# A change to a kernel

A Trainium2 kernel in raw Bass for eight cores. Each change is traced through the code before it is run; then its result is given, and at the end why.

## The inputs

From the reference program:

~~~python
kernel_name = 'mk_seq_postln_d1_jaxref_1024_cbb286'
def setup_inputs(seed: int = 0):
    np.random.seed(seed)
    _w = jnp.asarray
    def _L0_attn_setup():
        import jax, jax.numpy as jnp
        import numpy as np
        D_IN, W_POS = (1024, 128)
        POS2_, POS3_, SCR4_ = (144, 272, 403)
        B, S = (4, 4096)
        def _make_params():
            w_q = np.zeros((W_POS + 1, D_IN), dtype=np.float32)
            b_q = -np.ones(W_POS + 1, dtype=np.float32)
            for k in range(W_POS):
                w_q[k, POS3_ + k] = 2.0
            b_q[W_POS] = 1.0
            w_k = np.zeros((W_POS + 1, D_IN), dtype=np.float32)
            b_k = -np.ones(W_POS + 1, dtype=np.float32)
            for k in range(W_POS):
                w_k[k, POS2_ + k] = 2.0
            b_k[W_POS] = 0.0
            w_v = np.zeros((D_IN, D_IN), dtype=np.float32)
            b_v = np.zeros(D_IN, dtype=np.float32)
            b_v[SCR4_] = 1.0
            k_0 = np.zeros(W_POS + 1, dtype=np.float32)
            k_0[W_POS] = float(W_POS - 1)
            v_0 = np.zeros(D_IN, dtype=np.float32)
            return {k: jnp.asarray(v) for k, v in dict(w_q=w_q, b_q=b_q, w_k=w_k, b_k=b_k, w_v=w_v, b_v=b_v, k_0=k_0, v_0=v_0).items()}
        key = jax.random.key(seed)
        inp = {'x': jax.random.normal(key, (B, S, D_IN), dtype=jnp.float32)}
        inp.update(_make_params())
        return inp
    _L0_attn_in = _L0_attn_setup()
    def _L0_ffn_setup():
        import jax, jax.numpy as jnp
        import numpy as np
        ALPHA = 1.0
        key = jax.random.key(seed)
        ks = jax.random.split(key, 7)
        B, S, IN, OUT = (8, 8192, 1024, 1024)
        RANK, DDIM, UDIM = (4, 100, 50)
        return {'hidden_states': jax.random.normal(ks[0], (B, S, IN), dtype=jnp.float32), 'W': jax.random.normal(ks[1], (OUT, IN), dtype=jnp.float32) * 0.02, 'b': jax.random.normal(ks[2], (OUT,), dtype=jnp.float32) * 0.02, 'lora_down': jax.random.normal(ks[3], (RANK, DDIM), dtype=jnp.float32) * 0.1, 'lora_up': jax.random.normal(ks[4], (UDIM, RANK), dtype=jnp.float32) * 0.1, 'down_aux': jax.random.normal(ks[5], (DDIM, IN), dtype=jnp.float32) * 0.03, 'up_aux': jax.random.normal(ks[6], (OUT, UDIM), dtype=jnp.float32) * 0.03}
    _L0_ffn_in = _L0_ffn_setup()
    _d = {
        "L0_attn_x": _L0_attn_in["x"],
        "L0_attn_w_q": _L0_attn_in["w_q"],
        "L0_attn_b_q": _L0_attn_in["b_q"],
        "L0_attn_w_k": _L0_attn_in["w_k"],
        "L0_attn_b_k": _L0_attn_in["b_k"],
        "L0_attn_w_v": _L0_attn_in["w_v"],
        "L0_attn_b_v": _L0_attn_in["b_v"],
        "L0_attn_k_0": _L0_attn_in["k_0"],
        "L0_attn_v_0": _L0_attn_in["v_0"],
        "L0_ffn_W": _L0_ffn_in["W"],
        "L0_ffn_b": _L0_ffn_in["b"],
        "L0_ffn_lora_down": _L0_ffn_in["lora_down"],
        "L0_ffn_lora_up": _L0_ffn_in["lora_up"],
        "L0_ffn_down_aux": _L0_ffn_in["down_aux"],
        "L0_ffn_up_aux": _L0_ffn_in["up_aux"],
    }
    _x0 = _d["L0_attn_x"]
    _d["L0_attn_x"] = jax.random.normal(jax.random.fold_in(jax.random.key(seed), 1), (8, 2048, 1024), dtype=_x0.dtype)
    del _x0
    return _d
~~~

## The kernel

This version passes the check below. Parts that the changes do not touch are left out, as marked.

~~~python
# ... lines 1 to 5 stand in the diff
F32 = mybir.dt.float32
BF16 = mybir.dt.bfloat16
AX = mybir.AxisListType.X
OP = mybir.AluOpType
AF = mybir.ActivationFunctionType
S = 2048
D = 1024
NT = 16
ND = 8
EPS = 1e-5
WQ = 288
NS = 8
NWARM = 18
NFILL = 4
VU = ([(t, 0) for t in range(8)] + [(t, 1) for t in range(8)]
      + [(t, n) for t in range(8, NT) for n in range(2)])
VBANK = [u % 8 for u in range(16)] + [4 + u % 4 for u in range(8)] + [4 + u % 2 for u in range(8)]
VPREV = [max([p for p in range(u) if VBANK[p] == VBANK[u]], default=-1) for u in range(32)]
def build_nc():
    nc = bass.Bass("TRN2", target_bir_lowering=False)
    x_d = nc.dram_tensor("x", [S, D], F32, kind="ExternalInput")
    xP_d = nc.dram_tensor("xP", [16, 128, 1024], F32, kind="ExternalInput")
    wqkP_d = nc.dram_tensor("wqkP", [2, 128, 4 * WQ], F32, kind="ExternalInput")
# ... lines 29 to 45 stand in the diff
    def region(nbytes):
        off = top[0]
        top[0] += (nbytes + 31) // 32 * 32
        return off
    XT = at("XT", ND * S, BF16, region(ND * S * 2))
    WV = at("WV", ND * D, BF16, region(ND * D * 2))
    WQK = at("WQK", ND * WQ, BF16, region(ND * WQ * 2))
    o_stg = region(49152)
    STG = [at(f"stg{i}", 1024, F32, o_stg + i * 4096) for i in range(12)]
    PT = [at(f"pt{i}", S, BF16, o_stg + i * 4096) for i in range(4)]
    RING = [at(f"ring{i}", D, F32, o_stg + 16384 + i * 4096) for i in range(NS)]
    VH = at("VH", NT * D, BF16, region(NT * D * 2))
    QT = at("QT", S, BF16, region(S * 2))
    KT = at("KT", S, BF16, region(S * 2))
    QR = at("QR", S, BF16, region(S * 2))
    KE = at("KE", 512, BF16, region(1024))
    P = [at(f"p{i}", S, BF16, region(S * 2)) for i in range(2)]
    o_we = region(ND * D * 2)
    WEFF = at("WEFF", ND * D, BF16, o_we)
    WQS = at("WQS", ND * WQ, F32, o_we)
    X1B = [at(f"x1b{i}", D, BF16, region(D * 2)) for i in range(2)]
    o_x1t = region(4 * D * 2)
    X1T = [at(f"x1t{i}", D, BF16, o_x1t + i * D * 2) for i in range(4)]
    DAB = at("DAB", D, BF16, o_x1t)
    UAB = at("UAB", D, BF16, o_x1t + D * 2)
    BVB = at("BVB", D, F32, region(D * 4))
    V0B = at("V0B", D, F32, region(D * 4))
# ... lines 73 to 85 stand in the diff
    NM = at("NM", 16, F32, region(64))
    PS = at("PS", 16, F32, region(64))
# ... lines 88 to 94 stand in the diff
    R1 = at("R1", 16, F32, region(64))
    NM1 = at("NM1", 16, F32, region(64))
    MV2 = at("MV2", 32, F32, region(128))
    MN2 = at("MN2", 16, F32, region(64))
    LN2 = at("LN2", 16, F32, region(64))
    R2 = at("R2", 16, F32, region(64))
    NM2 = at("NM2", 16, F32, region(64))
    assert top[0] <= nc.sbuf_usable_end, top[0]
    PB = nc.alloc_psum_tensor("PB", [128, 4096], F32)
    def bank(b, n=1):
        return PB[:, b * 512:(b + n) * 512]
    sem = nc.alloc_semaphore
# ... lines 107 to 131 stand in the diff
        def _(sy):
            def load_x(k, slot):
                sy.dma_start(STG[slot][:, :], xP_d[k, :, :]).then_inc(q_xp[k], 16)
            def load_wv(k, slot):
                sy.dma_start(STG[slot][:, :], wvP_d[k, :, :]).then_inc(q_wv[k], 16)
            for p in range(4):
                load_x(p, p)
                load_wv(p, 4 + p)
            for p in range(4):
                load_x(4 + p, 8 + p)
            for p in range(4):
                sy.wait_ge(a_xp, p + 1)
                load_wv(4 + p, p)
            for h in range(2):
                sy.dma_start(WQS[:, 4 * h * WQ:4 * (h + 1) * WQ],
                             wqkP_d[h, :, :]).then_inc(q_wqk[h], 16)
            sy.dma_start(BCOL[:, :], bcols_d[:, :]).then_inc(q_bcol, 16)
            for p in range(4):
                sy.wait_ge(v_wv, p + 1)
                load_x(8 + p, 4 + p)
# ... lines 152 to 158 stand in the diff
            def p_transpose(j):
                sy.wait_ge(a_exp, j + 1)
                if j >= 4:
                    sy.wait_ge(t_pv, 2 * (j - 4) + 2)
# ... lines 163 to 182 stand in the diff
                    sy.dma_start(RING[i - 4][:, :],
# ... lines 184 to 196 stand in the diff
        def _(te):
            def warm(n):
                for _ in range(n):
                    te.matmul(bank(7), WZ[:, 0:128], WZ[:, :], start=True, stop=True)
            def qk(sc):
                bq, bk = (2, 3) if sc % 2 == 1 else (0, 1)
                if sc == 0:
                    te.wait_ge(a_wqk, 2)
                    te.wait_ge(v_v, 10)
                elif sc == 1:
                    te.wait_ge(v_v, 12)
                elif sc == 2:
                    te.wait_ge(a_qk, 2)
                else:
                    te.wait_ge(v_xp, 8)
                    te.wait_ge(a_qk, 4)
                for c in range(ND):
                    rhs = XT[:, c * S + sc * 512:c * S + (sc + 1) * 512]
                    iq = te.matmul(bank(bq), WQK[:, c * WQ:c * WQ + 128], rhs,
                                   start=(c == 0), stop=(c == ND - 1))
                    ik = te.matmul(bank(bk), WQK[:, c * WQ + 128:c * WQ + 256], rhs,
                                   start=(c == 0), stop=(c == ND - 1))
                iq.then_inc(t_qk, 1)
                ik.then_inc(t_qk, 1)
            def vmm(u, c):
                t, n = VU[u]
                return te.matmul(bank(VBANK[u]),
                                 XT[:, c * S + t * 128:c * S + (t + 1) * 128],
                                 WV[:, c * D + n * 512:c * D + (n + 1) * 512],
                                 start=(c == 0), stop=(c == ND - 1))
            def vblocks(us, p):
# ... lines 228 to 231 left out
                else:
                    for u in us:
                        vmm(u, 6)
                        vmm(u, 7).then_inc(t_v, 1)
            def vfirst():
                for p in range(4):
                    te.wait_ge(a_xp, p + 1)
                    te.wait_ge(v_wv, p + 1)
# ... lines 240 to 242 left out
                for p in range(4):
                    te.wait_ge(v_xp, p + 1)
                    vblocks(range(4, 8), p)
                for p in range(4):
                    te.wait_ge(a_wv, p + 1)
                    if p == 0:
                        for c in (0, 1):
                            for u in range(8, 12):
                                if c == 0:
                                    te.wait_ge(v_v, u - 7)
                                vmm(u, c)
                        for c in (0, 1):
                            for u in range(12, 16):
                                if c == 0:
                                    te.wait_ge(v_v, u - 7)
                                vmm(u, c)
                    else:
                        vblocks(range(8, 16), p)
            def vunit(u):
                te.wait_ge(v_v, VPREV[u] + 1)
                for c in range(ND):
                    ins = vmm(u, c)
                ins.then_inc(t_v, 1)
            def e2():
                te.wait_ge(a_qk, 6)
                for c in range(ND):
                    for n in range(4):
                        ins = te.matmul(PB[32 * n:32 * n + 32, 0:512],
                                        WQK[:, c * WQ + 256:c * WQ + 288],
                                        XT[:, c * S + n * 512:c * S + (n + 1) * 512],
# ... lines 273 to 315 stand in the diff
                if c == 0:
                    te.wait_ge(a_lora, 1)
                    te.wait_ge(v_v, 24)
# ... lines 319 to 326 stand in the diff
                    te.wait_ge(q_pt[i % 2], 16 * (i // 2 + 1))
                te.wait_ge(v_y, 2 * (i - 1) + n + 1) if i >= 1 else te.wait_ge(v_v, 31 + n)
                for c in range(NT):
                    ins = te.matmul(bank(4 + n), PT[i % 4][:, c * 128:(c + 1) * 128],
                                    VH[:, c * D + n * 512:c * D + (n + 1) * 512],
                                    start=(c == 0), stop=(c == NT - 1))
                ins.then_inc(t_pv, 1)
            def ffn(i, n):
                if n == 0:
                    te.wait_ge(q_x1t[i % 2], 16 * (i // 2 + 1))
                if i == 0:
                    te.wait_ge(v_weff, ND)
                else:
                    te.wait_ge(v_z, 2 * (i - 1) + n + 1)
                for c in range(ND):
                    ins = te.matmul(bank(6 + n), X1T[i % 4][:, c * 128:(c + 1) * 128],
# ... lines 343 to 348 stand in the diff
            qk(0)
            qk(1)
            te.wait_ge(a_xp, 8)
            vunit(16)
            qk(2)
            vunit(17)
            qk(3)
            vunit(18)
# ... lines 357 to 369 stand in the diff
            vunit(26)
            ct(1)
            vunit(27)
            vunit(28)
            scores(1)
            vunit(29)
            ct(2)
            vunit(30)
            ct(3)
            vunit(31)
            for i in range(NT):
                if i + 2 < NT:
                    scores(i + 2)
                pv(i, 0)
                if i < 2:
                    ct(4 + 2 * i)
# ... lines 386 to 397 stand in the diff
            ve.memset(EPSC[:, :], EPS / 4).then_inc(v_init, 1)
            def cast_wv(k):
                h, p = divmod(k, 4)
                ve.wait_ge(q_wv[k], 16)
                ve.tensor_copy(
                    WV[:, :].rearrange("p (c w) -> p c w",
                                       c=ND)[:, 2 * p:2 * p + 2, h * 512:(h + 1) * 512],
                    STG[4 + k][:, :].rearrange("p (c w) -> p c w", c=2)).then_inc(v_wv, 1)
            def cast_x(k, slot):
                sc, p = divmod(k, 4)
                ve.wait_ge(q_xp[k], 16)
                ve.tensor_copy(
                    XT[:, :].rearrange("p (c w) -> p c w",
                                       c=ND)[:, 2 * p:2 * p + 2, sc * 512:(sc + 1) * 512],
                    STG[slot][:, :].rearrange("p (c w) -> p c w", c=2)).then_inc(v_xp, 1)
            def vevac(u):
                t, n = VU[u]
                ve.wait_ge(t_v, u + 1)
                ve.tensor_copy(VH[:, t * D + n * 512:t * D + (n + 1) * 512],
# ... lines 417 to 422 stand in the diff
                                 negate=True).then_inc(v_nm, 1)
            def row_sum(j):
                ve.wait_ge(a_ps, j + 1)
                ve.tensor_scalar(LS[:, j:j + 1], LACC[:, j:j + 1], PS[:, j:j + 1], 2.0,
                                 OP.add, OP.mult)
                ve.drain()
                ve.reciprocal(RLH[:, j:j + 1], LS[:, j:j + 1]).then_inc(v_rl, 1)
            def y_half(i, n):
                sl = slice(n * 512, (n + 1) * 512)
                ve.wait_ge(t_pv, 2 * i + n + 1)
                if n == 0:
                    ve.wait_ge(g_xs, i + 1)
                ve.scalar_tensor_tensor(RING[i % NS][:, sl], bank(4 + n), RLH[:, i:i + 1],
                                        RING[i % NS][:, sl], OP.mult, OP.add).then_inc(v_y, 1)
                ve.drain()
# ... lines 438 to 447 stand in the diff
                    ve.wait_ge(q_w, 128)
                ve.tensor_tensor(WEFF[:, c * D:(c + 1) * D], bank(6, 2),
                                 WEFF[:, c * D:(c + 1) * D], OP.add).then_inc(v_weff, 1)
            def z_half(i, n):
                sl = slice(n * 512, (n + 1) * 512)
                ve.wait_ge(t_ffn, 2 * i + n + 1)
                if n == 0:
                    ve.wait_ge(g_yb, i + 1)
                ve.tensor_tensor(RING[i % NS][:, sl], RING[i % NS][:, sl], bank(6 + n),
                                 OP.add).then_inc(v_z, 1)
                ve.drain()
# ... lines 459 to 468 stand in the diff
                cast_x(4 + p, 8 + p)
                vevac(p)
            for u in range(4, 16):
                vevac(u)
            for p in range(4):
# ... lines 474 to 482 stand in the diff
            vevac(26)
            weff(1)
            row_sum(0)
            vevac(27)
            vevac(28)
            smax(1)
            vevac(29)
            weff(2)
            vevac(30)
            weff(3)
            row_sum(1)
            vevac(31)
            for i in range(NT):
                if i + 2 < NT:
                    smax(i + 2)
                y_half(i, 0)
                if i < 2:
                    weff(4 + 2 * i)
                if i + 2 < NT:
                    row_sum(i + 2)
                y_half(i, 1)
# ... lines 504 to 517 stand in the diff
            def cast_wqk(h):
                ac.wait_ge(q_wqk[h], 16)
                ac.activation(WQK[:, 4 * h * WQ:4 * (h + 1) * WQ],
                              WQS[:, 4 * h * WQ:4 * (h + 1) * WQ], AF.Copy).then_inc(a_wqk, 1)
            def cast_wv(k):
                h, p = divmod(k, 4)
                ac.wait_ge(q_wv[k], 16)
                ac.activation(
                    WV[:, :].rearrange("p (c w) -> p c w",
                                       c=ND)[:, 2 * p:2 * p + 2, h * 512:(h + 1) * 512],
                    STG[p][:, :].rearrange("p (c w) -> p c w", c=2), AF.Copy).then_inc(a_wv, 1)
            def cast_x(k, slot):
                sc, p = divmod(k, 4)
                ac.wait_ge(q_xp[k], 16)
                ac.activation(
                    XT[:, :].rearrange("p (c w) -> p c w",
                                       c=ND)[:, 2 * p:2 * p + 2, sc * 512:(sc + 1) * 512],
                    STG[slot][:, :].rearrange("p (c w) -> p c w", c=2),
                    AF.Copy).then_inc(a_xp, 1)
            def qk_evac(sc):
                bq, bk = (2, 3) if sc % 2 == 1 else (0, 1)
                if sc == 0:
                    ac.wait_ge(q_bcol, 16)
                ac.wait_ge(t_qk, 2 * sc + 2)
                ac.activation(QT[:, sc * 512:(sc + 1) * 512], bank(bq), AF.Identity,
                              bias=BCOL[:, 0:1], scale=1.0).then_inc(a_qk, 1)
                ac.activation(KT[:, sc * 512:(sc + 1) * 512], bank(bk), AF.Identity,
                              bias=BCOL[:, 1:2], scale=1.0).then_inc(a_qk, 1)
            def pexp(j):
                ac.wait_ge(v_nm, j + 1)
                if j >= 2:
                    ac.wait_ge(q_pt[j % 2], 16 * (j // 2))
                ac.activation(P[j % 2][:, :], bank(0, 4), AF.Exp, bias=NM[:, j:j + 1], scale=1.0,
                              accum_out=LACC[:, j:j + 1]).then_inc(a_exp, 1)
                ac.activation(PS[:, j:j + 1], M2[:, 2 * j + 1:2 * j + 2], AF.Exp,
                              bias=NM[:, j:j + 1], scale=1.0).then_inc(a_ps, 1)
            def rstd1(i):
                ac.wait_ge(v_ag1, i + 1)
                ac.activation(LN1[:, i:i + 1], MV1[:, 2 * i + 1:2 * i + 2], AF.Ln,
                              bias=EPSC[:, :], scale=1.0).then_inc(a_ln1, 1)
                ac.wait_ge(a_ln1, i + 1)
# ... lines 559 to 564 stand in the diff
                ac.wait_ge(a_n1, i + 1)
                if i >= 2:
                    ac.wait_ge(q_x1t[i % 2], 16 * (i // 2))
                ac.activation(X1B[i % 2][:, :], RING[i % NS][:, :], AF.Identity,
                              bias=NM1[:, i:i + 1], scale=R1[:, i:i + 1]).then_inc(a_x1b, 1)
            def rstd2(i):
                ac.wait_ge(v_ag2, i + 1)
                ac.activation(LN2[:, i:i + 1], MV2[:, 2 * i + 1:2 * i + 2], AF.Ln,
                              bias=EPSC[:, :], scale=1.0).then_inc(a_ln2, 1)
                ac.wait_ge(a_ln2, i + 1)
# ... lines 575 to 593 stand in the diff
                cast_wv(4 + p)
            for h in range(2):
                cast_wqk(h)
            for p in range(4):
                cast_x(8 + p, 4 + p)
            for sc in range(4):
                qk_evac(sc)
# ... lines 601 to 632 stand in the diff
            g.dma_start(DAB[0:100, :], da_d[:, :]).then_inc(q_lora, 16)
            g.dma_start(UAB[0:50, :], uaT_d[:, :]).then_inc(q_lora, 16)
            g.dma_start(LDB[0:100, :], ldT_d[:, :]).then_inc(q_lora, 16)
            g.dma_start(LUB[0:50, :], lu_d[:, :]).then_inc(q_lora, 16)
            for i in range(NS):
                g.dma_start(RING[i][:, :], x_d[i * 128:(i + 1) * 128, :]).then_inc(q_x[i], 16)
            def add_bv(i):
                g.wait_ge(q_x[i], 16)
                g.tensor_tensor(RING[i % NS][:, :], RING[i % NS][:, :], BVB[:, :],
                                OP.add).then_inc(g_xb, 1)
            def add_sink(i):
                add_bv(i)
                g.wait_ge(v_rl, i + 1)
                if i >= 1:
                    g.wait_ge(g_xs, i)
                g.tensor_scalar(VT[:, :], V0B[:, :], PS[:, i:i + 1], RLH[:, i:i + 1],
                                OP.mult, OP.mult).then_inc(g_vt, 1)
                g.wait_ge(g_vt, i + 1)
                g.wait_ge(g_xb, i + 1)
                g.tensor_tensor(RING[i % NS][:, :], RING[i % NS][:, :], VT[:, :],
                                OP.add).then_inc(g_xs, 1)
            def add_bias(i):
                g.wait_ge(a_x1b, i + 1)
                g.tensor_scalar(RING[i % NS][:, :], RING[i % NS][:, :], R1[:, i:i + 1],
                                NM1[:, i:i + 1], OP.mult, OP.add).then_inc(g_x1, 1)
                g.wait_ge(g_x1, i + 1)
                g.tensor_tensor(RING[i % NS][:, :], RING[i % NS][:, :], BB[:, :],
                                OP.add).then_inc(g_yb, 1)
            g.wait_ge(q_v0b, 16)
            g.wait_ge(q_bvb, 16)
            g.tensor_tensor(V0B[:, :], V0B[:, :], BVB[:, :], OP.subtract).then_inc(g_dv, 1)
            g.wait_ge(g_dv, 1)
            g.tensor_scalar(BVB[:, :], BVB[:, :], 0.5, None, OP.mult).then_inc(g_dv, 1)
            g.wait_ge(g_dv, 2)
            g.wait_ge(q_bb, 16)
            add_sink(0)
            for i in range(NT):
                if i >= 1:
                    add_bias(i - 1)
                if i + 1 < NT:
                    add_sink(i + 1)
            add_bias(NT - 1)
    return nc
_NC_CACHE = {}
def pieces(a, blocks):
    v = a.reshape(blocks, 512, 4, 2, 128).transpose(0, 2, 4, 3, 1)
    return np.ascontiguousarray(v.reshape(blocks * 4, 128, 1024))
def kernel(**inp):
    x = np.ascontiguousarray(np.asarray(inp["L0_attn_x"], dtype=np.float32))
    wq = np.asarray(inp["L0_attn_w_q"], dtype=np.float32)
    bq = np.asarray(inp["L0_attn_b_q"], dtype=np.float32)
    wk = np.asarray(inp["L0_attn_w_k"], dtype=np.float32)
    bk = np.asarray(inp["L0_attn_b_k"], dtype=np.float32)
    wv = np.asarray(inp["L0_attn_w_v"], dtype=np.float32)
    bv = np.asarray(inp["L0_attn_b_v"], dtype=np.float32)
    k0 = np.asarray(inp["L0_attn_k_0"], dtype=np.float32)
    v0 = np.asarray(inp["L0_attn_v_0"], dtype=np.float32)
    W = np.asarray(inp["L0_ffn_W"], dtype=np.float32)
    b = np.asarray(inp["L0_ffn_b"], dtype=np.float32)
    ld = np.asarray(inp["L0_ffn_lora_down"], dtype=np.float32)
    lu = np.asarray(inp["L0_ffn_lora_up"], dtype=np.float32)
    da = np.asarray(inp["L0_ffn_down_aux"], dtype=np.float32)
    ua = np.asarray(inp["L0_ffn_up_aux"], dtype=np.float32)
# ... lines 696 to 729 stand in the diff
    nc = _NC_CACHE["nc"]
    in_maps = []
    for core in range(8):
        m = dict(common)
        m["x"] = np.ascontiguousarray(x[core])
        m["xP"] = pieces(x[core], 4)
        in_maps.append(m)
    res = run_bass_kernel_spmd(nc, in_maps, core_ids=list(range(8)))
    out = np.stack([np.asarray(res.results[core]["out"]) for core in range(8)], axis=0)
    return out.astype(np.float32)
~~~

## The check

Each version is built for the chip and then run in the instruction-level simulator with its race detector on. The run must end, and the outputs must be finite and agree with the reference within bounds. A version can fail by a data race, a semaphore race, a deadlock, NaN or inf, wrong values, a read of memory that it has not written, or a refusal by the build. The simulator fills memory that was never written with NaN and refuses most reads of bytes that still belong to an earlier tile.

## Change 1, to the kernel above

~~~diff
--- before.py
+++ after.py
@@ -1,5 +1,4 @@
 import numpy as np
-import ml_dtypes
 import concourse.bass as bass
 import concourse.mybir as mybir
 from concourse.bass_utils import run_bass_kernel_spmd
@@ -29,17 +28,18 @@
     bcols_d = nc.dram_tensor("bcols", [128, 3], F32, kind="ExternalInput")
     wvP_d = nc.dram_tensor("wvP", [8, 128, 1024], F32, kind="ExternalInput")
     bvb_d = nc.dram_tensor("bvb", [128, D], F32, kind="ExternalInput")
-    k0m_d = nc.dram_tensor("k0m", [128, 1], F32, kind="ExternalInput")
-    k0e_d = nc.dram_tensor("k0e", [2, 1], F32, kind="ExternalInput")
+    k0m_d = nc.dram_tensor("k0m", [128, 32], F32, kind="ExternalInput")
+    k0e_d = nc.dram_tensor("k0e", [128, 32], F32, kind="ExternalInput")
     v0b_d = nc.dram_tensor("v0b", [128, D], F32, kind="ExternalInput")
     bb_d = nc.dram_tensor("bb", [128, D], F32, kind="ExternalInput")
     WT_d = nc.dram_tensor("WT", [D, D], F32, kind="ExternalInput")
     da_d = nc.dram_tensor("da", [100, D], F32, kind="ExternalInput")
     uaT_d = nc.dram_tensor("uaT", [50, D], F32, kind="ExternalInput")
-    ldT_d = nc.dram_tensor("ldT", [100, 4], F32, kind="ExternalInput")
-    lu_d = nc.dram_tensor("lu", [50, 4], F32, kind="ExternalInput")
-    sel_d = nc.dram_tensor("sel", [128, 512], BF16, kind="ExternalInput")
+    ldT_d = nc.dram_tensor("ldT", [100, 32], F32, kind="ExternalInput")
+    lu_d = nc.dram_tensor("lu", [50, 32], F32, kind="ExternalInput")
     out_d = nc.dram_tensor("out", [S, D], F32, kind="ExternalOutput")
+    qrow_d = nc.dram_tensor("qrow", [4, 512], BF16, kind="Internal")
+    sink_d = nc.dram_tensor("sink", [4, 512], F32, kind="Internal")
     top = [16512]
     def at(name, cols, dt, off):
         return nc.alloc_sbuf_tensor_at(name, [128, cols], dt, offset=off)
@@ -73,13 +73,13 @@
     BB = at("BB", D, F32, region(D * 4))
     VT = at("VT", D, F32, region(D * 4))
     AB = at("AB", D, BF16, region(D * 2))
-    UB = at("UB", D, BF16, region(D * 2))
-    LDB = at("LDB", 4, BF16, region(32))
-    LUB = at("LUB", 4, BF16, region(32))
-    SEL = at("SEL", 512, BF16, region(1024))
+    UB = at("UB", 512, BF16, region(1024))
+    LDB = at("LDB", 32, BF16, region(64))
+    LUB = at("LUB", 32, BF16, region(64))
+    SK = at("SK", 512, F32, region(2048))
     WZ = at("WZ", 512, BF16, region(1024))
-    K0M = at("K0M", 1, BF16, region(32))
-    K0E = at("K0E", 1, BF16, region(32))
+    K0M = at("K0M", 32, BF16, region(64))
+    K0E = at("K0E", 32, BF16, region(64))
     BCOL = at("BCOL", 3, F32, region(32))
     EPSC = at("EPSC", 1, F32, region(32))
     M2 = at("M2", 32, F32, region(128))
@@ -88,7 +88,7 @@
     LACC = at("LACC", 16, F32, region(64))
     LS = at("LS", 16, F32, region(64))
     RLH = at("RLH", 16, F32, region(64))
-    ST = at("ST", 24, F32, region(96))
+    ST = at("ST", 36, F32, region(160))
     MV1 = at("MV1", 32, F32, region(128))
     MN1 = at("MN1", 16, F32, region(64))
     LN1 = at("LN1", 16, F32, region(64))
@@ -107,25 +107,26 @@
     q_wqk = [sem(f"q_wqk{i}") for i in range(2)]
     q_xp = [sem(f"q_xp{i}") for i in range(16)]
     q_wv = [sem(f"q_wv{i}") for i in range(8)]
-    q_bcol, q_bvb, q_v0b, q_bb, q_k0, q_sel = (
-        sem(n) for n in ("q_bcol", "q_bvb", "q_v0b", "q_bb", "q_k0", "q_sel"))
+    q_bcol, q_bvb, q_v0b, q_bb, q_k0, q_qrow, q_qr, q_srow, q_sk = (
+        sem(n) for n in ("q_bcol", "q_bvb", "q_v0b", "q_bb", "q_k0", "q_qrow", "q_qr",
+                                "q_srow", "q_sk"))
     q_lora, q_w = sem("q_lora"), sem("q_w")
     q_pt = [sem(f"q_pt{i}") for i in range(2)]
     q_x1t = [sem(f"q_x1t{i}") for i in range(2)]
     q_x = [sem(f"q_x{i}") for i in range(NT)]
     q_out = [sem(f"q_out{i}") for i in range(NS)]
-    t_qk, t_e2, t_qr, t_sink, t_v, t_s = (
-        sem(n) for n in ("t_qk", "t_e2", "t_qr", "t_sink", "t_v", "t_s"))
+    t_qk, t_e2, t_sink, t_v, t_s = (sem(n) for n in ("t_qk", "t_e2", "t_sink", "t_v", "t_s"))
     t_lora, t_ct, t_pv, t_ffn = (sem(n) for n in ("t_lora", "t_ct", "t_pv", "t_ffn"))
-    v_init, v_xp, v_wv, v_v, v_sink, v_nm = (
-        sem(n) for n in ("v_init", "v_xp", "v_wv", "v_v", "v_sink", "v_nm"))
+    v_init, v_xp, v_wv, v_v, v_nm = (
+        sem(n) for n in ("v_init", "v_xp", "v_wv", "v_v", "v_nm"))
     v_rl, v_y, v_ag1, v_weff, v_z, v_ag2 = (
         sem(n) for n in ("v_rl", "v_y", "v_ag1", "v_weff", "v_z", "v_ag2"))
-    a_wqk, a_wv, a_xp, a_qk, a_e2, a_qr, a_exp, a_ps = (
-        sem(n) for n in ("a_wqk", "a_wv", "a_xp", "a_qk", "a_e2", "a_qr", "a_exp", "a_ps"))
+    a_wqk, a_wv, a_xp, a_qk, a_e2, a_sk, a_exp, a_ps = (
+        sem(n) for n in ("a_wqk", "a_wv", "a_xp", "a_qk", "a_e2", "a_sk", "a_exp", "a_ps"))
     a_lora, a_ln1, a_r1, a_n1, a_x1b, a_ln2, a_r2, a_n2, a_out = (
         sem(n) for n in ("a_lora", "a_ln1", "a_r1", "a_n1", "a_x1b", "a_ln2", "a_r2", "a_n2",
                          "a_out"))
+    v_mn1, v_mn2, v_out = (sem(n) for n in ("v_mn1", "v_mn2", "v_out"))
     g_dv, g_xb, g_vt, g_xs, g_x1, g_yb = (sem(n) for n in ("g_dv", "g_xb", "g_vt", "g_xs", "g_x1", "g_yb"))
     with nc.Block() as blk:
         @blk.sync
@@ -152,7 +153,6 @@
             for p in range(4):
                 sy.wait_ge(v_xp, p + 1)
                 load_x(12 + p, 8 + p)
-            sy.dma_start(SEL[:, :], sel_d[:, :]).then_inc(q_sel, 16)
             sy.dma_start(V0B[:, :], v0b_d[:, :]).then_inc(q_v0b, 16)
             sy.dma_start(BVB[:, :], bvb_d[:, :]).then_inc(q_bvb, 16)
             sy.dma_start(BB[:, :], bb_d[:, :]).then_inc(q_bb, 16)
@@ -163,20 +163,31 @@
                 sy.dma_start_transpose(PT[j % 4][:, :].rearrange("p (c q) -> p c q", c=NT),
                                        P[j % 2][:, :]).then_inc(q_pt[j % 2], 16)
             def store(k):
-                if k < NT - 1:
-                    sy.wait_ge(a_out, k + 1)
-                    sy.dma_start(out_d[k * 128:(k + 1) * 128, :],
-                                 RING[k % NS][:, :]).then_inc(q_out[k % NS], 16)
-                else:
-                    for n in range(2):
-                        sy.wait_ge(a_out, k + 1 + n)
-                        sy.dma_start(out_d[k * 128:(k + 1) * 128, n * 512:(n + 1) * 512],
-                                     RING[k % NS][:, n * 512:(n + 1) * 512]
-                                     ).then_inc(q_out[k % NS], 16)
+                sy.wait_ge(a_out, k + 1)
+                sy.dma_start(out_d[k * 128:(k + 1) * 128, :],
+                             RING[k % NS][:, :]).then_inc(q_out[k % NS], 16)
+            def x1_transpose(i):
+                sy.wait_ge(a_x1b, i + 1)
+                if i >= 4:
+                    sy.wait_ge(t_ffn, 2 * (i - 4) + 2)
+                sy.dma_start_transpose(X1T[i % 4][:, :].rearrange("p (c q) -> p c q", c=ND),
+                                       X1B[i % 2][:, :]).then_inc(q_x1t[i % 2], 16)
+            sy.wait_ge(a_e2, 1)
+            sy.dma_start(qrow_d[:, :], KE[1:128:32, :]).then_inc(q_qrow, 16)
+            sy.wait_ge(q_qrow, 16)
+            sy.dma_start(QR[0:128:32, :],
+                         qrow_d.rearrange("(o n) s -> o (n s)", o=1).broadcast_to([4, S])
+                         ).then_inc(q_qr, 16)
+            sy.wait_ge(a_sk, 1)
+            sy.dma_start(sink_d[:, :], SK[0:128:32, :]).then_inc(q_srow, 16)
+            sy.wait_ge(q_srow, 16)
+            sy.dma_start(M2[:, :].rearrange("p (j k) -> p j k", k=2)[:, :, 1],
+                         sink_d.rearrange("n (j p) -> p (n j)", p=128),
+                         allow_slow_non_contiguous=True).then_inc(q_sk, 16)
             p_transpose(0)
             p_transpose(1)
             for i in range(NT):
-                if i >= 3:
+                if 3 <= i < NT - 1:
                     store(i - 3)
                 if 4 <= i < 12:
                     sy.wait_ge(q_out[i - 4], 16)
@@ -184,13 +195,12 @@
                                  x_d[(i + 4) * 128:(i + 5) * 128, :]).then_inc(q_x[i + 4], 16)
                 if i + 2 < NT:
                     p_transpose(i + 2)
-                sy.wait_ge(a_x1b, i + 1)
-                if i >= 4:
-                    sy.wait_ge(t_ffn, 2 * (i - 4) + 2)
-                sy.dma_start_transpose(X1T[i % 4][:, :].rearrange("p (c q) -> p c q", c=ND),
-                                       X1B[i % 2][:, :]).then_inc(q_x1t[i % 2], 16)
-            for k in range(NT - 3, NT):
+                x1_transpose(i)
+            for k in range(NT - 4, NT - 1):
                 store(k)
+            sy.wait_ge(a_out, NT)
+            sy.dma_start(out_d[(NT - 1) * 128:NT * 128, 0:512],
+                         RING[NS - 1][:, 0:512]).then_inc(q_out[NS - 1], 16)
             for r in range(NS):
                 sy.wait_ge(q_out[r], 48 if r == NS - 1 else 32)
         @blk.tensor
@@ -273,43 +283,44 @@
                                         start=(c == 0), stop=(c == ND - 1),
                                         tile_position=(0, 32 * n))
                 ins.then_inc(t_e2, 1)
-            def spread_q():
+            def sinks():
                 te.wait_ge(a_e2, 1)
-                te.wait_ge(q_sel, 16)
+                te.wait_ge(a_qk, 8)
+                te.wait_ge(q_k0, 32)
                 for n in range(4):
-                    ins = te.matmul(bank(n), SEL[:, n * 128:(n + 1) * 128], KE[:, :],
-                                    start=True, stop=True)
-                ins.then_inc(t_qr, 1)
-            def sinks():
-                te.wait_ge(a_lora, 1)
-                te.wait_ge(q_k0, 32)
-                for j in range(NT):
-                    te.matmul(PB[:, j:j + 1], QT[:, j * 128:(j + 1) * 128],
-                              K0M[:, :], start=True, stop=False)
-                    ins = te.matmul(PB[:, j:j + 1], QR[0:2, j * 128:(j + 1) * 128],
-                                    K0E[0:2, :], start=False, stop=True)
+                    te.matmul(PB[32 * n:32 * n + 32, 512:1024], K0M[:, :],
+                              QT[:, n * 512:(n + 1) * 512], start=True, stop=False,
+                              tile_position=(0, 32 * n))
+                for n in range(4):
+                    ins = te.matmul(PB[32 * n:32 * n + 32, 512:1024], K0E[32 * n:32 * n + 2, :],
+                                    KE[32 * n:32 * n + 2, :], start=False, stop=True,
+                                    tile_position=(32 * n, 32 * n))
                 ins.then_inc(t_sink, 1)
             def lora():
-                te.wait_ge(a_qr, 1)
+                te.wait_ge(a_sk, 1)
                 te.wait_ge(q_lora, 64)
+                for h in range(2):
+                    for n in range(2):
+                        te.matmul(PB[32 * n:32 * n + 32, h * 512:(h + 1) * 512], LDB[0:100, :],
+                                  DAB[0:100, h * 512:(h + 1) * 512], start=True, stop=True,
+                                  tile_position=(0, 32 * n))
                 for n in range(2):
-                    te.matmul(PB[0:4, n * 512:(n + 1) * 512], LDB[0:100, :],
-                              DAB[0:100, n * 512:(n + 1) * 512], start=True, stop=True)
-                for n in range(2):
-                    ins = te.matmul(PB[0:4, (2 + n) * 512:(3 + n) * 512], LUB[0:50, :],
-                                    UAB[0:50, n * 512:(n + 1) * 512], start=True, stop=True)
+                    ins = te.matmul(PB[32 * n:32 * n + 32, 1024:1536], LUB[0:50, :],
+                                    UAB[0:50, n * 512:(n + 1) * 512], start=True, stop=True,
+                                    tile_position=(0, 32 * n))
                 ins.then_inc(t_lora, 1)
             def scores(j):
                 if j == 0:
-                    te.wait_ge(v_sink, 1)
+                    te.wait_ge(a_lora, 1)
+                    te.wait_ge(q_qr, 16)
                 else:
                     te.wait_ge(a_exp, j)
                 for n in range(4):
                     te.matmul(bank(n), QT[:, j * 128:(j + 1) * 128],
                               KT[:, n * 512:(n + 1) * 512], start=True, stop=False)
                 for n in range(4):
-                    ins = te.matmul(bank(n), QR[32 * n:32 * n + 2, j * 128:(j + 1) * 128],
-                                    KE[32 * n:32 * n + 2, :], start=False, stop=True,
+                    ins = te.matmul(bank(n), QR[32 * n:32 * n + 1, j * 128:(j + 1) * 128],
+                                    KE[32 * n:32 * n + 1, :], start=False, stop=True,
                                     tile_position=(32 * n, 0))
                 ins.then_inc(t_s, 1)
             def ct(c):
@@ -319,8 +330,9 @@
                 else:
                     te.wait_ge(v_weff, c)
                 for n in range(2):
-                    ins = te.matmul(bank(6 + n), AB[0:4, c * 128:(c + 1) * 128],
-                                    UB[0:4, n * 512:(n + 1) * 512], start=True, stop=True)
+                    ins = te.matmul(bank(6 + n), AB[32 * n:32 * n + 4, c * 128:(c + 1) * 128],
+                                    UB[32 * n:32 * n + 4, :], start=True, stop=True,
+                                    tile_position=(32 * n, 0))
                 ins.then_inc(t_ct, 1)
             def pv(i, n):
                 if n == 0:
@@ -343,6 +355,17 @@
                                     WEFF[:, c * D + n * 512:c * D + (n + 1) * 512],
                                     start=(c == 0), stop=(c == ND - 1))
                 ins.then_inc(t_ffn, 1)
+            def ffn_end():
+                i = NT - 1
+                te.wait_ge(v_y, 2 * i + 1)
+                for q, dst in ((2, bank(7)[:, 0:256]), (3, bank(4)[:, 0:256])):
+                    if q == 2:
+                        te.wait_ge(v_z, 2 * (i - 1) + 2)
+                    for c in range(ND):
+                        ins = te.matmul(dst, X1T[i % 4][:, c * 128:(c + 1) * 128],
+                                        WEFF[:, c * D + q * 256:c * D + (q + 1) * 256],
+                                        start=(c == 0), stop=(c == ND - 1))
+                    ins.then_inc(t_ffn, 1)
             te.wait_ge(v_init, 1)
             warm(NWARM)
             vfirst()
@@ -357,13 +380,12 @@
             e2()
             vunit(19)
             vunit(20)
-            spread_q()
+            sinks()
             vunit(21)
             vunit(22)
             lora()
             vunit(23)
             vunit(24)
-            sinks()
             vunit(25)
             ct(0)
             scores(0)
@@ -386,12 +408,14 @@
                 pv(i, 1)
                 if i < 2:
                     ct(5 + 2 * i)
-                else:
+                elif i < NT - 2:
                     ffn(i - 2, 0)
                     ffn(i - 2, 1)
-            for i in range(NT - 2, NT):
+            for i in range(NT - 4, NT - 1):
                 ffn(i, 0)
                 ffn(i, 1)
+            ffn(NT - 1, 0)
+            ffn_end()
         @blk.vector
         def _(ve):
             ve.memset(WZ[:, :], 0.0).then_inc(v_init, 1)
@@ -417,6 +441,8 @@
                                bank(VBANK[u])).then_inc(v_v, 1)
             def smax(j):
                 ve.wait_ge(t_s, j + 1)
+                if j == 0:
+                    ve.wait_ge(q_sk, 16)
                 ve.reduce_max(M2[:, 2 * j:2 * j + 1], bank(0, 4), axis=AX)
                 ve.drain()
                 ve.tensor_reduce(NM[:, j:j + 1], M2[:, 2 * j:2 * j + 2], axis=AX, op=OP.max,
@@ -438,10 +464,11 @@
                 ve.bn_stats(ST[:, 6 * n:6 * n + 6], RING[i % NS][:, sl])
             def aggr1(i):
                 ve.drain()
-                ve.bn_aggr(MV1[:, 2 * i:2 * i + 2], ST[:, 0:12])
+                ve.bn_aggr(MV1[:, 2 * i:2 * i + 2],
+                           ST[:, 0:12]).then_inc(v_ag1, 1)
                 ve.drain()
                 ve.tensor_scalar_mul(MN1[:, i:i + 1], MV1[:, 2 * i:2 * i + 1],
-                                     -1.0).then_inc(v_ag1, 1)
+                                     -1.0).then_inc(v_mn1, 1)
             def weff(c):
                 ve.wait_ge(t_ct, c + 1)
                 if c == 0:
@@ -459,10 +486,31 @@
                 ve.bn_stats(ST[:, 12 + 6 * n:18 + 6 * n], RING[i % NS][:, sl])
             def aggr2(i):
                 ve.drain()
-                ve.bn_aggr(MV2[:, 2 * i:2 * i + 2], ST[:, 12:24])
+                ve.bn_aggr(MV2[:, 2 * i:2 * i + 2],
+                           ST[:, 12:24]).then_inc(v_ag2, 1)
                 ve.drain()
                 ve.tensor_scalar_mul(MN2[:, i:i + 1], MV2[:, 2 * i:2 * i + 1],
-                                     -1.0).then_inc(v_ag2, 1)
+                                     -1.0).then_inc(v_mn2, 1)
+            def z_end():
+                i = NT - 1
+                ve.wait_ge(g_yb, i + 1)
+                for q in range(4):
+                    sl = slice(q * 256, (q + 1) * 256)
+                    src = (bank(6)[:, 0:256], bank(6)[:, 256:512], bank(7)[:, 0:256],
+                           bank(4)[:, 0:256])[q]
+                    ve.wait_ge(t_ffn, 2 * i + max(q, 1))
+                    ve.tensor_tensor(RING[i % NS][:, sl], RING[i % NS][:, sl], src, OP.add)
+                    ve.drain()
+                    ve.bn_stats(ST[:, 12 + 6 * q:18 + 6 * q], RING[i % NS][:, sl])
+                ve.drain()
+                ve.bn_aggr(MV2[:, 2 * i:2 * i + 2], ST[:, 12:36]).then_inc(v_ag2, 1)
+                ve.drain()
+                ve.tensor_scalar_mul(MN2[:, i:i + 1], MV2[:, 2 * i:2 * i + 1],
+                                     -1.0).then_inc(v_mn2, 1)
+                ve.wait_ge(a_r2, i + 1)
+                ve.tensor_scalar(RING[i % NS][:, 512:1024], RING[i % NS][:, 512:1024],
+                                 MV2[:, 2 * i:2 * i + 1], R2[:, i:i + 1],
+                                 OP.subtract, OP.mult).then_inc(v_out, 1)
             for p in range(4):
                 cast_wv(p)
             for p in range(4):
@@ -474,9 +522,6 @@
                 cast_x(12 + p, 8 + p)
             for u in range(16, 25):
                 vevac(u)
-            ve.wait_ge(t_sink, 1)
-            ve.tensor_copy(M2[:, :].rearrange("p (j k) -> p j k", k=2)[:, :, 1],
-                           PB[:, 0:NT]).then_inc(v_sink, 1)
             vevac(25)
             weff(0)
             smax(0)
@@ -504,14 +549,15 @@
                 aggr1(i)
                 if i < 2:
                     weff(5 + 2 * i)
-                else:
+                elif i < NT - 2:
                     z_half(i - 2, 0)
                     z_half(i - 2, 1)
                     aggr2(i - 2)
-            for i in range(NT - 2, NT):
+            for i in range(NT - 4, NT - 1):
                 z_half(i, 0)
                 z_half(i, 1)
                 aggr2(i)
+            z_end()
         @blk.scalar
         def _(ac):
             ac.preload_act_table_set("natural_log_exp_and_others")
@@ -559,6 +605,7 @@
                 ac.activation(R1[:, i:i + 1], LN1[:, i:i + 1], AF.Exp,
                               scale=-0.5).then_inc(a_r1, 1)
                 ac.wait_ge(a_r1, i + 1)
+                ac.wait_ge(v_mn1, i + 1)
                 ac.activation(NM1[:, i:i + 1], MN1[:, i:i + 1], AF.Copy,
                               scale=R1[:, i:i + 1]).then_inc(a_n1, 1)
             def x1b(i):
@@ -575,19 +622,14 @@
                 ac.activation(R2[:, i:i + 1], LN2[:, i:i + 1], AF.Exp,
                               scale=-0.5).then_inc(a_r2, 1)
                 ac.wait_ge(a_r2, i + 1)
+                ac.wait_ge(v_mn2, i + 1)
                 ac.activation(NM2[:, i:i + 1], MN2[:, i:i + 1], AF.Copy,
                               scale=R2[:, i:i + 1]).then_inc(a_n2, 1)
             def norm2(i):
                 ac.wait_ge(a_n2, i + 1)
-                if i < NT - 1:
-                    ac.activation(RING[i % NS][:, :], RING[i % NS][:, :], AF.Identity,
-                                  bias=NM2[:, i:i + 1], scale=R2[:, i:i + 1]).then_inc(a_out, 1)
-                else:
-                    for n in range(2):
-                        sl = slice(n * 512, (n + 1) * 512)
-                        ac.activation(RING[i % NS][:, sl], RING[i % NS][:, sl], AF.Identity,
-                                      bias=NM2[:, i:i + 1],
-                                      scale=R2[:, i:i + 1]).then_inc(a_out, 1)
+                w = D if i < NT - 1 else 512
+                ac.activation(RING[i % NS][:, 0:w], RING[i % NS][:, 0:w], AF.Identity,
+                              bias=NM2[:, i:i + 1], scale=R2[:, i:i + 1]).then_inc(a_out, 1)
             for p in range(4):
                 cast_x(p, p)
             for p in range(4):
@@ -601,32 +643,35 @@
             ac.wait_ge(t_e2, 1)
             ac.activation(KE[:, :], bank(0), AF.Identity,
                           bias=BCOL[:, 2:3], scale=1.0).then_inc(a_e2, 1)
-            ac.wait_ge(t_qr, 1)
-            ac.activation(QR[:, :], bank(0, 4), AF.Copy).then_inc(a_qr, 1)
+            ac.wait_ge(t_sink, 1)
+            ac.activation(SK[:, :], bank(1), AF.Copy).then_inc(a_sk, 1)
             ac.wait_ge(t_lora, 1)
-            ac.activation(AB[0:4, :], PB[0:4, 0:1024], AF.Copy)
-            ac.activation(UB[0:4, :], PB[0:4, 1024:2048], AF.Copy).then_inc(a_lora, 1)
+            ac.activation(AB[0:64, :], PB[0:64, 0:1024], AF.Copy)
+            ac.activation(UB[0:64, :], PB[0:64, 1024:1536], AF.Copy).then_inc(a_lora, 1)
             pexp(0)
             pexp(1)
             ac.wait_ge(v_init, 2)
             for i in range(NT):
-                if i >= 3:
+                if 3 <= i < NT - 1:
                     rstd2(i - 3)
                     norm2(i - 3)
                 if i + 2 < NT:
                     pexp(i + 2)
                 rstd1(i)
                 x1b(i)
-            for i in range(NT - 3, NT):
+            for i in range(NT - 4, NT):
                 rstd2(i)
                 norm2(i)
+            ac.wait_ge(v_out, 1)
+            ac.dma_start(out_d[(NT - 1) * 128:NT * 128, 512:1024],
+                         RING[NS - 1][:, 512:1024]).then_inc(q_out[NS - 1], 16)
         @blk.gpsimd
         def _(g):
-            g.dma_start(K0M[:, :], k0m_d[:, :]).then_inc(q_k0, 16)
-            g.dma_start(K0E[0:2, :], k0e_d[:, :]).then_inc(q_k0, 16)
             g.wait_ge(a_wqk, 2)
             g.wait_ge(v_xp, 8)
             g.wait_ge(a_xp, 8)
+            g.dma_start(K0M[:, :], k0m_d[:, :]).then_inc(q_k0, 16)
+            g.dma_start(K0E[:, :], k0e_d[:, :]).then_inc(q_k0, 16)
             for c in range(ND):
                 g.dma_start(WEFF[:, c * D:(c + 1) * D],
                             WT_d[c * 128:(c + 1) * 128, :]).then_inc(q_w, 16)
@@ -696,34 +741,36 @@
     wqkT = np.zeros((D, WQ), dtype=np.float32)
     wqkT[:, 0:128] = wq[:128].T
     wqkT[:, 128:256] = wk[:128].T
-    wqkT[:, 256] = wq[128]
-    wqkT[:, 257] = wk[128]
+    wqkT[:, 256] = wk[128]
+    wqkT[:, 257] = wq[128]
     bcols = np.zeros((128, 3), dtype=np.float32)
     bcols[:, 0] = bq[:128]
     bcols[:, 1] = bk[:128]
-    bcols[0::32, 2] = bq[128]
-    bcols[1::32, 2] = bk[128]
-    sel = np.zeros((128, 512), dtype=ml_dtypes.bfloat16)
-    for n in range(4):
-        sel[32 * n, n * 128 + 1:(n + 1) * 128:32] = 1.0
-    k0e = np.zeros((2, 1), dtype=np.float32)
-    k0e[1, 0] = k0[128]
+    bcols[0::32, 2] = bk[128]
+    bcols[1::32, 2] = bq[128]
+    k0m = np.zeros((128, 32), dtype=np.float32)
+    k0m[:, 0] = k0[:128]
+    k0e = np.zeros((128, 32), dtype=np.float32)
+    k0e[1::32, 0] = k0[128]
+    ldT = np.zeros((100, 32), dtype=np.float32)
+    ldT[:, 0:4] = ld.T
+    luT = np.zeros((50, 32), dtype=np.float32)
+    luT[:, 0:4] = lu
     common = dict(
         wqkP=np.ascontiguousarray(
             wqkT.reshape(2, 4, 128, WQ).transpose(0, 2, 1, 3).reshape(2, 128, 4 * WQ)),
         bcols=bcols,
         wvP=pieces(wv, 2),
         bvb=np.ascontiguousarray(np.tile(bv[None, :], (128, 1))),
-        k0m=np.ascontiguousarray(k0[:128, None]),
+        k0m=k0m,
         k0e=k0e,
         v0b=np.ascontiguousarray(np.tile(v0[None, :], (128, 1))),
         bb=np.ascontiguousarray(np.tile(b[None, :], (128, 1))),
         WT=np.ascontiguousarray(W.T),
         da=np.ascontiguousarray(da),
         uaT=np.ascontiguousarray(ua.T),
-        ldT=np.ascontiguousarray(ld.T),
-        lu=np.ascontiguousarray(lu),
-        sel=sel,
+        ldT=ldT,
+        lu=luT,
     )
     if "nc" not in _NC_CACHE:
         _NC_CACHE["nc"] = build_nc()
~~~

### Trace

**Step 1. Hunks.**
- Import: `ml_dtypes` goes.
- DRAM: `k0m`, `k0e`, `ldT` and `lu` widen to 32 columns; `sel` goes; `qrow` (bf16) and `sink` (f32) become internal scratch.
- SBUF: `UB` is 512 columns, `SK` is new, `LDB/LUB/K0M/K0E` are 32 wide, and `ST` holds 36.
- Semaphores: `q_qrow, q_qr, q_srow, q_sk, a_sk, v_mn1, v_mn2, v_out` are added; `q_sel, t_qr, a_qr, v_sink` go.
- Sync: the q row and the sinks travel through DRAM; stores are regrouped and the last one is split.
- PE: `sinks` uses bank 1, `lora` banks 0-2, `scores` has K=1 tails, `ct` uses row tiles, and `ffn_end` uses banks 7 and 4.
- DVE: `smax(0)` waits on `q_sk`, `v_ag*` moves to `bn_aggr`, and `z_end` is new.
- ACT: it waits on `v_mn*`, fills `SK`, writes 64-partition `AB/UB`, and issues the last DMA.
- GpSimd: the `K0M/K0E` loads move behind three waits.
- Host: the k and q rows swap; padded arrays.

**Step 2. Space.** Growth is -1024 (UB) +64 +2048 (SK) -1024 (SEL) +64 +64 (ST) = +192 bytes. Full sum: 16512 + 32768 + 16384 + 4608 + 49152 + 32768 = 152192. QT/KT/QR 12288, KE 1024, P 8192, WEFF 16384, X1B 4096 and X1T 8192 give 202368. Four f32 rows give 218752. AB, UB, LDB/LUB, SK, WZ and K0M/K0E give 225152. The small ones add 1440: 226592. The 224 KiB end is 229376; `usable_end` itself is not printed. The start at 16512 suggests that the scratch lies below, leaving 2784 bytes.

**Step 3. KE and the swapped rows.** `wqkT[:, 256] = wk[128]`, so e2 puts k-ext at KE row 32n and q-ext at 32n+1, for token block n; `bcols` swaps alike. `KE[1:128:32, :]` is partitions 1, 33, 65, 97, which is [4,512], matching `qrow_d`; the DMA waits `a_e2` 1. After `q_qrow` 16, the [1,2048] view is broadcast to four rows at QR 0, 32, 64, 96. `scores` reads `QR[32n:32n+1]` and `KE[32n:32n+1]`: q-ext of the query times k-ext of block n, into bank(n). It waits `q_qr` 16. Rows of QR that no one wrote are not read.

**Step 4. Sinks arithmetic.** `k0m[:,0]` is k0; `k0e[1::32,0]` covers rows 1, 33, 65, 97. For block n the first matmul gives k0·QT on partition 32n, and the second adds KE row 32n times 0 plus row 32n+1 times k0[128]. M=32 covers each quadrant, so `SK` from bank(1) reads 128 written partitions. `SK[0:128:32]` goes to sink [4,512]. The view "n (j p) -> p (n j)" puts token (4n+j)*128+p at row p, column 4n+j, and M2's odd columns are [128,16]. The layouts agree.

**Step 5. Is bank 1 free, and do the tiles clash?** Bank 1 last held K of qk(2), read by `a_qk` 6; `sinks` waits `a_qk` 8 and so also has QT complete. In each quadrant the order is start=True, then start=False, and the zero region is bank × quadrant by the Trainium skill's PSUM page, so no group clears another. The four tail matmuls sit on tiles (32n,32n): different row tiles, one bank, different quadrants. That page quotes a vendor warning on different row tiles in one bank, yet its measured error is for the same bank and quadrant. Each quadrant here receives one such tail, preceded by a K=128 matmul spanning every row group, so the shared-quadrant case does not arise. This keeps some residual risk.

**Step 6. lora and ct.** `lora` waits `a_sk` 1, after which ACT has read bank 0 (KE) and bank 1; bank 2 was read by `a_qk` 7. Outputs fill partitions 0-63 of banks 0, 1 and 2. `AB[0:64,:]` reads 1024 columns and `UB[0:64,:]` reads 512: all written. UB rows 32n..32n+3 hold half n; AB rows are replicated at 0 and 32. `ct` pairs them at row 32n into bank 6+n, two different banks. Width 32 loads match `LDB[0:100,:]` and `LUB[0:50,:]`. `scores(0)` waits `a_lora`, the last ACT read of banks 0-2; bank 3 was freed at `a_qk` 8.

**Step 7. Could the early waits lock?** GpSimd loads K0M after `a_wqk` 2, `v_xp` 8, `a_xp` 8. qk(3) already needs `v_xp` 8, and none of the three depends on sinks. Sync holds at `a_e2`, then `a_sk`, before `p_transpose(0)`; its input loads are all issued earlier, so PE reaches sinks. DVE runs vevac 16..25, weff(0), smax(0); the last needs `t_s` 1 and `q_sk` 16. pexp(0) follows. No cycle appears.

**Step 8. Removed waits.** `v_sink` protected M2's sink column and bank 0. The first is now `q_sk` in `smax(0)`, which orders NM and, through `v_nm`, `pexp`'s read of M2; later j follow on the same DVE queue. The second is `a_lora`.

**Step 9. Split of v_ag.** `bn_aggr` raises `v_ag1`; ACT reads MV1 variance after it. MN1 is read after `v_mn1` i+1. RING's y writes were drained before `bn_aggr`, so `x1b` sees them. The same holds for `v_ag2` and `v_mn2`. GpSimd reads R1 and NM1 only after `a_x1b`.

**Step 10. Loop shift.** PE runs ffn 0..11 at i=2..13, then 12, 13, 14 and 15; DVE matches. ACT norms 0..11 at i=3..14, then 12..15. Sync stores 0..11 at i=3..14. Trip i=14: store(11) needs `a_out` 12, from z(11) at DVE i=13 and ffn(11) at PE i=13. `x1_transpose(15)` needs `t_ffn` 24, ffn(11), also before the tail. `x1b(15)` needs `q_x1t[1]` 112, seven odd transposes through 13. Ring reloads at i=8..11 need stores 4..7, unchanged. It closes without a cycle.

**Step 11. ffn_end and z_end.** ffn(15,0) raises `t_ffn` to 31. `v_y` 31 means y_half(15,0) has read bank 4; `v_z` 30 means z(14,1) has read bank 7. Quarters 2 and 3 raise `t_ffn` to 32 and 33. `z_end` waits 30+max(q,1): 31, 31, 32, 33, with sources bank 6 twice, 7, 4. Destination columns agree with WEFF's q*256. ST slices run 12..36 with equal counts of 256, drained before `bn_aggr`. `v_z` stays at 30, and nothing waits beyond it.

**Step 12. The last store.** DVE raises `v_ag2` and `v_mn2` to 16 before waiting `a_r2` 16, so ACT can proceed. DVE normalises columns 512:1024 by (x-mean)*rstd while ACT does 0:512: disjoint. Could the DMA semaphore be ambiguous? `q_out[7]` gets 16 from store(7), observed at i=11, then 16 from sync and 16 from ACT; only the final wait on 48 remains, needing both. ACT's DMA waits `v_out` 1. It is plain, so the transpose exclusivity rule is not involved.

**Step 13. Leftovers.** No printed line uses `ml_dtypes`, `SEL` or `a_qr`. DMAs that cast are on GpSimd; the new Sync and ACT ones keep dtype. The stated non-contiguous flag covers the M2 load, whose acceptance is builder behaviour.

**Step 14. Weighing.** No fault was found. The riskiest access is the diagonal tile write into bank 1, closed by its separate quadrants; next are the DRAM round trips, closed by `q_qrow`, `q_srow`, `q_qr` and `q_sk`. The forecast is a pass, with some doubt left for builder rules.

Verdict before the run: it passes the check (chance of passing: 80 in 100).

### Result

The version passed the check. It also gave the right result on a Trainium2 chip.

## Why change 1 passed

A near version deadlocked:

~~~text
DeadlockException: Deadlock detected!
simulate(): machine quiescent with 5 timeline(s) still parked — deadlock:
  Core 0: PE is stuck at I-710 (EventSemaphore, just before kernel.py:307): q_qr (Sem132) is 0 and must be >= 16. Nothing found on this core adds to it.
  Core 0: SP is stuck at I-163 (EventSemaphore, just before kernel.py:163): a_exp (Sem191) is 0 and must be >= 1. ACT I-2518 (Activation, kernel.py:584) would add 1, but comes 1 instruction after I-2517, where ACT is stuck; 15 more instructions would add to it.
[cut]
~~~

From that version to this one:

~~~diff
--- before.py
+++ after.py
@@ -173,4 +173,16 @@
                 sy.dma_start_transpose(X1T[i % 4][:, :].rearrange("p (c q) -> p c q", c=ND),
                                        X1B[i % 2][:, :]).then_inc(q_x1t[i % 2], 16)
+            sy.wait_ge(a_e2, 1)
+            sy.dma_start(qrow_d[:, :], KE[1:128:32, :]).then_inc(q_qrow, 16)
+            sy.wait_ge(q_qrow, 16)
+            sy.dma_start(QR[0:128:32, :],
+                         qrow_d.rearrange("(o n) s -> o (n s)", o=1).broadcast_to([4, S])
+                         ).then_inc(q_qr, 16)
+            sy.wait_ge(a_sk, 1)
+            sy.dma_start(sink_d[:, :], SK[0:128:32, :]).then_inc(q_srow, 16)
+            sy.wait_ge(q_srow, 16)
+            sy.dma_start(M2[:, :].rearrange("p (j k) -> p j k", k=2)[:, :, 1],
+                         sink_d.rearrange("n (j p) -> p (n j)", p=128),
+                         allow_slow_non_contiguous=True).then_inc(q_sk, 16)
             p_transpose(0)
             p_transpose(1)
~~~

The easiest break is the route that replaced `spread_q`. `scores(0)` now waits `te.wait_ge(q_qr, 16)`, and the only increment is `.then_inc(q_qr, 16)` on Sync's broadcast into `QR[0:128:32, :]`. `smax(0)` likewise needs `q_sk`, raised only by Sync's load into `M2`.

The block also stands before `p_transpose(0)`, whose `sy.wait_ge(a_exp, j + 1)` needs `pexp(0)`, hence `smax(0)` and `scores(0)`. Its own waits on other engines, `a_e2` and `a_sk`, come from ACT before `pexp(0)`, with `e2` and `sinks` before `scores(0)` on PE, so no cycle forms. By the code, the block would deadlock if it stood after `p_transpose(0)` (not run).

The near version lacks exactly this block. Its message shows PE parked with `q_qr` at 0 and "Nothing found on this core adds to it", and SP at `a_exp` 0, already in `p_transpose(0)`. ACT, one instruction short of adding to `a_exp`, is likely waiting in `pexp(0)` on `v_nm`.

The deciding rule comes from code and message: every wait needs an increment whose own issue does not depend on that wait. In the version that passed, each DRAM reload also follows its store's full 16 (`q_qrow`, `q_srow`), the completion rule of the Trainium skill's DMA page.

The trace in hindsight. One clause of step 7 is too wide: Sync's input loads are not "all issued earlier", since its loop still loads later rows of `x_d` into `RING`. PE needs none of those before `sinks`, so the argument stands. Step 7 decided it: Sync "holds at `a_e2`, then `a_sk`, before `p_transpose(0)`", and `smax(0)` needs `q_sk`; step 3 traced `q_qr` to its DMA. The recounted numbers hold: 226592 bytes, `t_ffn` 24, `q_x1t[1]` 112 and the final 48.

Step 2 guessed where the scratch lies because `usable_end` is not printed; the pass settles that the space assert holds. Step 13 left acceptance of the non-contiguous `M2` load to the builder; the pass settles that too. Step 5's doubt over diagonal tiles in bank 1 rested on the different-quadrant reading; the chip's right result agrees with it for this schedule.

To carry over. When a change replaces an on-chip spread by a DMA round trip through DRAM, find the one issuer of each new semaphore's increment, and check that it stands on its queue ahead of any wait that depends on the consumer.
